# A change to a kernel

A Trainium2 kernel in Tile for eight cores. Each change is traced through the code before it is run; then its result is given, and at the end why.

## The inputs

From the reference program:

~~~python
kernel_name = 'mk_seq_postln_d1_jaxref_r8_ff2d49'
_drawn_inputs = setup_float32
def setup_float32(seed: int=0):
    np.random.seed(seed)
    _w = jnp.asarray
    def _L0_attn_setup():
        import jax, jax.numpy as jnp
        import numpy as np
        B, S, D = (2, 256, 256)
        H, G = (16, 4)
        HD = D // H
        KV = HD * G
        key = jax.random.key(0)
        ks = jax.random.split(key, 5)
        scale = 1.0 / np.sqrt(D)
        return {'x': jax.random.normal(ks[0], (B, S, D), dtype=jnp.float32), 'Wqkv': jax.random.normal(ks[1], (D, D + 2 * KV), dtype=jnp.float32) * scale, 'bqkv': jax.random.normal(ks[2], (D + 2 * KV,), dtype=jnp.float32) * 0.01, 'Wout': jax.random.normal(ks[3], (D, D), dtype=jnp.float32) * scale, 'bout': jax.random.normal(ks[4], (D,), dtype=jnp.float32) * 0.01}
    _L0_attn_in = _L0_attn_setup()
    def _L0_ffn_setup():
        import jax, jax.numpy as jnp
        import numpy as np
        GROUP_SIZE = 64
        def ternary_quant(w_fp32, g=GROUP_SIZE):
            w = w_fp32.astype(jnp.bfloat16)
            w_g = w.reshape(-1, g)
            scale = jnp.clip(jnp.mean(jnp.abs(w_g), axis=-1, keepdims=True), 1e-08, None)
            q = jnp.clip(jnp.round(w_g / scale), -1, 1)
            w_hat = (q * scale).reshape(w.shape)
            return w + jax.lax.stop_gradient(w_hat - w)
        def rms_norm(x):
            eps = jnp.finfo(x.dtype).eps.astype(jnp.float32)
            xf = x.astype(jnp.float32)
            inv = jax.lax.rsqrt(jnp.mean(xf * xf, axis=-1, keepdims=True) + eps)
            return (xf * inv).astype(x.dtype)
        key = jax.random.key(0)
        k1, k2, k3 = jax.random.split(key, 3)
        B, S, D = (2, 256, 256)
        H = 4 * D
        x = jax.random.normal(k1, (B, S, D), dtype=jnp.float32).astype(jnp.bfloat16)
        w_gate_up = jax.random.normal(k2, (2 * H, D), dtype=jnp.float32) * 0.02
        w_proj = jax.random.normal(k3, (D, H), dtype=jnp.float32) * 0.02
        return {'x': x, 'w_gate_up': w_gate_up, 'w_proj': w_proj}
    _L0_ffn_in = _L0_ffn_setup()
    _d = {'L0_attn_x': _L0_attn_in['x'], 'L0_attn_Wqkv': _L0_attn_in['Wqkv'], 'L0_attn_bqkv': _L0_attn_in['bqkv'], 'L0_attn_Wout': _L0_attn_in['Wout'], 'L0_attn_bout': _L0_attn_in['bout'], 'L0_ffn_w_gate_up': _L0_ffn_in['w_gate_up'], 'L0_ffn_w_proj': _L0_ffn_in['w_proj']}
    _x0 = _d['L0_attn_x']
    _d['L0_attn_x'] = jax.random.normal(jax.random.fold_in(jax.random.key(0), 1), (16, 256, 256), dtype=_x0.dtype)
    del _x0
    return _d
def setup_float32(seed=0):
    import zlib
    import numpy as np
    out = dict(_drawn_inputs(seed))
    spreads = {}
    factors = {'L0_attn_bqkv': 5.485, 'L0_attn_bout': 5.462}
    for name, (base, spread) in spreads.items():
        noise = np.random.default_rng([zlib.crc32(name.encode()), seed]).standard_normal(out[name].shape)
        drawn = base * np.exp(spread * noise) if base else spread * noise
        out[name] = jnp.asarray(drawn.astype(out[name].dtype))
    for name, factor in factors.items():
        out[name] = (out[name] * factor).astype(out[name].dtype)
    return out
def setup_inputs():
    return {k: jnp.asarray(v).astype(jnp.bfloat16) for k, v in setup_float32(0).items()}
~~~

## The kernel

This version passes the check below.

~~~python
from contextlib import ExitStack
from concourse import mybir, bass
from concourse.libnrt import ArmIdentity
from concourse.kernels.custom_comms.operand import get_peer_info
ALL = ("core_a", "core_b", "hbm")
BF = mybir.dt.bfloat16
F32 = mybir.dt.float32
ACT = mybir.ActivationFunctionType
ALU = mybir.AluOpType
AX = mybir.AxisListType
ET = mybir.EngineType
MAGIC = 12582912.0
ORDER = """
ident mset D D D D D D trx0 trx1 xe0 D wkp D xe1 wqp1 D bq K0 K1 qsA wqp0 V0 bps D bcol D qsB Ke0 trx3 qmA D
Ke1 Q0 xe3 Ve0 Q3 Qe00 Qe01 qmB K3 qrA V3 Qe31 S0 Ke3 S1 qrB E0 Q1 Qe30 qzB Ve3 V1 qzA trx2 E1 S2 Qe11 wTB
Qe10 D D E2 D Ve1 S3 xe2 wTA weB Q2 wsB E3 weA V2 S4 wsA Qe20 K2 PV00 Qe21 Ve2 E4 Ke2 S5 PV01 E5 S6 N0 D D D D
E6 D A0 S7 Ae0 PV10 E7 B0 S8 L0 D E8 PV11 S9 Lp0 N1 D E9 D S10 D A1 D D Ln0 Ae1 D PV20 E10 B1 C0 S11 L1 S12
E11 Ce0 G01 Lp1 E12 G00 Ln1 PV21 a01 C1 S13 a00 N2 S14 Ce1 D E13 m01 D G03 m00 A2 G02 a03 q01 E14 S15 m03 PV30
q00 D a02 D q03 G10 E15 m02 Ae2 D PV31 q02 v10 B2 a10 N3 G11 L2 A3 Lp2 Y0 Ae3 m10 a11 q10 Ln2 R0 m11 B3 i0 C2
q11 Y1 L3 ip0 Ce2 z0 Lp3 G20 R1 Ln3 a20 G22 v20 i1 zp0 C3 D a22 G21 Ce3 ip1 o0 m22 G30 m20 a21 z1 v21 G23 sd0
a30 q22 G31 q20 m21 a23 m30 G32 zp1 q21 m23 a31 G33 q30 o1 q23 Y2 v31 a33 sd1 m31 a32 m33 R2 m32 q31 q33 Y3
q32 i2 ip2 z2 R3 i3 ip3 zp2 z3 o2 sd2 zp3 o3 sd3
""".split()
ENG = dict(
Ae0="DVE", Ae1="DVE", Ae2="ACT", Ae3="ACT", Ce0="DVE", Ce1="ACT", Ce2="DVE", Ce3="DVE", Ke0="ACT", Ke1="DVE",
Ke2="DVE", Ke3="DVE", Ln0="ACT", Ln1="DVE", Ln2="ACT", Ln3="DVE", Qe00="DVE", Qe01="ACT", Qe10="DVE",
Qe11="DVE", Qe20="DVE", Qe21="DVE", Qe30="DVE", Qe31="ACT", Ve0="DVE", Ve1="DVE", Ve2="ACT", Ve3="DVE",
bcol="ACT", bq="ACT", m10="DVE", m20="Pool", m21="DVE", m31="Pool", o0="ACT", o1="ACT", o2="DVE", o3="DVE",
q00="DVE", q01="Pool", q02="Pool", q03="DVE", q10="Pool", q11="ACT", q20="DVE", q21="ACT", q22="ACT",
q23="DVE", q30="DVE", q31="ACT", q32="ACT", q33="DVE", qmA="Pool", qmB="Pool", qzA="DVE", qzB="Pool",
wkp="Pool", wqp0="ACT", wqp1="Pool", xe0="ACT", xe1="ACT", xe2="DVE", xe3="DVE")
CFG = dict(
mode0='t', nq0=4, late0=0, mode1='s', nq1=2, late1=1, mode2='s', nq2=4, late2=0, mode3='s', nq3=4, late3=0,
ev01=1, ev00=1, ev02=1, ev21=1, ev31=1, ev10=1, ev13=1, ev20=1, ev12=1)
def input_shard_spec():
    return {
        "L0_attn_x": (ALL, None, None),
        "L0_ffn_w_gate_up": (ALL, None),
        "L0_ffn_w_proj": (None, ALL),
    }
def kernel(tc, ins, outs):
    nc = tc.nc
    out = outs[0]
    x, wqkv, bqkv = ins["L0_attn_x"], ins["L0_attn_Wqkv"], ins["L0_attn_bqkv"]
    wout, bout = ins["L0_attn_Wout"], ins["L0_attn_bout"]
    wgu, wpj = ins["L0_ffn_w_gate_up"], ins["L0_ffn_w_proj"]
    phys = {ArmIdentity(k, n=128).logical: k for k in range(128)}
    p0 = ArmIdentity(phys[0], n=128).pa
    sum_incs = sum(get_peer_info(ArmIdentity(phys[r], n=128).pa, p0).peer_dma_mask.bit_count() for r in range(1, 8))
    with ExitStack() as es:
        cp = es.enter_context(tc.sbuf_pool(name="const", bufs=1))
        wk = es.enter_context(tc.sbuf_pool(name="work", bufs=2))
        ptp = es.enter_context(tc.sbuf_pool(name="pt", bufs=8))
        psc = es.enter_context(tc.psum_pool(name="psc", bufs=2))
        psb = es.enter_context(tc.psum_pool(name="psb", bufs=4))
        def T(shape, dt, name):
            return cp.tile(shape, dt, name=name)
        xs = T([128, 4, 256], BF, "xs")
        wq_raw = T([128, 2, 384], BF, "wq_raw")
        wl = T([128, 768], BF, "wl")
        brow = T([1, 384], BF, "brow")
        borow = T([1, 256], BF, "borow")
        wo = T([128, 2, 256], BF, "wo")
        ident = T([128, 128], BF, "ident")
        dz = T([128, 384], BF, "dz")
        wqp = T([128, 2, 16, 32], BF, "wqp")
        wkp = T([128, 2, 4, 32], BF, "wkp")
        ones_row = T([1, 128], BF, "ones_row")
        ones_col = T([128, 1], BF, "ones_col")
        mhalf = T([128, 1], F32, "mhalf")
        bqrow = T([1, 16, 32], BF, "bqrow")
        bkrow = T([1, 4, 32], BF, "bkrow")
        v1 = T([128, 4, 4, 17], BF, "v1")
        warm = T([128, 1], F32, "warm")
        bcol = T([128, 8], F32, "bcol")
        xT = T([128, 4, 2, 128], BF, "xT")
        kT = T([128, 4, 128], BF, "kT")
        qT = T([128, 4, 4, 128], BF, "qT")
        wall = T([128, 8, 768], BF, "wall")
        recv = T([128, 8, 4, 256], BF, "recv")
        wsend = T([128, 768], BF, "wsend")
        wabs = T([128, 12], F32, "wabs")
        wsc = T([128, 12], BF, "wsc")
        wrc = T([128, 12], F32, "wrc")
        wrt = T([128, 12, 64], BF, "wrt")
        wqz = T([128, 12, 64], BF, "wqz")
        cc = es.enter_context(tc.collective(replica_groups=[list(range(8))], shared_outs=[wall[:], recv[:]], sems=6))
        es.enter_context(tc.manual_schedule(engines={ET.PE, ET.Activation, ET.DVE, ET.Pool, ET.SP}))
        V = {"DVE": nc.vector, "Pool": nc.gpsimd}
        def copy(eng, out, in_):
            if eng == "ACT":
                nc.scalar.activation(out=out, in_=in_, func=ACT.Copy)
            else:
                V[eng].tensor_copy(out=out, in_=in_)
        flat3 = lambda t: t.rearrange("p a b -> p (a b)")
        xr = x[:, :, :].rearrange("b (j p) d -> p (b j) d", p=128)
        nc.sync.dma_start(out=xs[:, 0:2, :], in_=xr[:, 0:2, :])
        nc.scalar.dma_start(out=wq_raw[:], in_=wqkv[:, :].rearrange("(k p) n -> p k n", p=128))
        nc.sync.dma_start(out=brow[:], in_=bqkv[:].rearrange("(o n) -> o n", o=1))
        nc.sync.dma_start(out=wl[:, 0:512].rearrange("p (a d) -> p a d", a=2),
                          in_=wgu[:, :].rearrange("(a p) d -> p a d", p=128))
        nc.sync.dma_start(out=wl[:, 512:768].rearrange("p (a d) -> p a d", a=2),
                          in_=wpj[:, :].rearrange("(a p) d -> p a d", p=128))
        nc.sync.dma_start(out=xs[:, 2:4, :], in_=xr[:, 2:4, :])
        nc.sync.dma_start(out=wo[:], in_=wout[:, :].rearrange("(k p) n -> p k n", p=128))
        nc.sync.dma_start(out=borow[:], in_=bout[:].rearrange("(o n) -> o n", o=1))
        slots = {}
        def bank(name, shape, dt=F32):
            if name not in slots:
                slots[name] = psb.tile(shape, dt, name=name, tag="b")
            return slots[name]
        def pair(name):
            if name not in slots:
                slots[name] = psc.tile([128, 2, 512], F32, name=name, tag="sc")
            return slots[name]
        tasks = {}
        def task(name, fn, alloc=None):
            tasks[name] = (fn, alloc)
        def layer(name, alloc=None):
            def deco(fn):
                task(name, fn, alloc)
                return fn
            return deco
        @layer("ident")
        def _():
            nc.gpsimd.memset(ident[:], 1.0)
            nc.gpsimd.affine_select(out=ident[:], in_=ident[:], compare_op=ALU.is_equal, fill=0.0,
                                    base=0, pattern=[[-1, 128]], channel_multiplier=1)
        @layer("mset")
        def _():
            nc.vector.memset(warm[:], 0.0)
            nc.vector.memset(dz[:], 1.0)
            nc.vector.memset(bqrow[:], 0.0)
            nc.vector.memset(bkrow[:], 0.0)
            nc.vector.memset(bkrow[:, :, 16:17], 1.0)
            nc.vector.memset(ones_row[:], 1.0)
            nc.vector.memset(wqp[:, :, :, 16:32], 0.0)
            nc.vector.memset(wkp[:, :, :, 16:32], 0.0)
            nc.vector.memset(v1[:, :, :, 16:17], 1.0)
            nc.vector.memset(ones_col[:], 1.0)
            nc.vector.memset(mhalf[:], -0.5)
            nc.scalar.activation(out=warm[:], in_=warm[:], func=ACT.Exp)
        task("wkp", lambda e: copy(e, wkp[:, :, :, 0:16],
                                   wq_raw[:, :, 256:320].rearrange("p k (g d) -> p k g d", d=16)))
        for k in range(2):
            task(f"wqp{k}", lambda e, k=k: copy(e, wqp[:, k, :, 0:16],
                                                wq_raw[:, k, 0:256].rearrange("p (h d) -> p h d", d=16)))
        @layer("bq")
        def _(e):
            copy(e, bqrow[:, :, 0:16], brow[:, 0:256].rearrange("p (h d) -> p h d", d=16))
            copy(e, bkrow[:, :, 0:16], brow[:, 256:320].rearrange("p (h d) -> p h d", d=16))
        @layer("bps", lambda: bank("bps", [128, 512]))
        def _():
            bps = bank("bps", [128, 512])
            for c in range(4):
                nc.tensor.matmul(bps[:, c:c + 1], lhsT=flat3(bqrow[:, 4 * c:4 * c + 4, :]), rhs=ones_row[:, 0:1],
                                 start=True, stop=True)
            nc.tensor.matmul(bps[:, 4:5], lhsT=flat3(bkrow[:]), rhs=ones_row[:, 0:1], start=True, stop=True)
        task("bcol", lambda e: copy(e, bcol[:, 0:5], slots["bps"][:, 0:5]))
        def projections(u):
            tpn, kpn, qpn, vpn = f"tp{u}", f"kp{u}", f"qp{u}", f"vp{u}"
            @layer(f"trx{u}", lambda: bank(tpn, [128, 2, 128], BF))
            def _():
                tp = bank(tpn, [128, 2, 128], BF)
                for kc in range(2):
                    nc.tensor.transpose(tp[:, kc, :], xs[:, u, kc * 128:(kc + 1) * 128], ident[:])
            task(f"xe{u}", lambda e: copy(e, xT[:, u], slots[tpn][:]))
            @layer(f"K{u}", lambda: bank(kpn, [128, 512]))
            def _():
                kp = bank(kpn, [128, 512])
                for kc in range(2):
                    nc.tensor.matmul(kp[:, 0:128], lhsT=flat3(wkp[:, kc]), rhs=xT[:, u, kc, :],
                                     start=(kc == 0), stop=(kc == 1))
            @layer(f"Ke{u}")
            def _(e):
                if e == "ACT":
                    nc.scalar.activation(out=kT[:, u], in_=slots[kpn][:, 0:128], func=ACT.Identity, bias=bcol[:, 4:5])
                else:
                    nc.vector.tensor_scalar(out=kT[:, u], in0=slots[kpn][:, 0:128], scalar1=bcol[:, 4:5],
                                            scalar2=None, op0=ALU.add)
            @layer(f"Q{u}", lambda: bank(qpn, [128, 512]))
            def _():
                qp = bank(qpn, [128, 512])
                for c in range(4):
                    for kc in range(2):
                        nc.tensor.matmul(qp[:, c * 128:(c + 1) * 128], lhsT=flat3(wqp[:, kc, 4 * c:4 * c + 4, :]),
                                         rhs=xT[:, u, kc, :], start=(kc == 0), stop=(kc == 1))
            def q_evac(e, h):
                qp = slots[qpn]
                if e == "ACT":
                    for c in (2 * h, 2 * h + 1):
                        nc.scalar.activation(out=qT[:, u, c, :], in_=qp[:, c * 128:(c + 1) * 128], func=ACT.Identity,
                                             bias=bcol[:, c:c + 1])
                else:
                    nc.vector.tensor_tensor(
                        out=qT[:, u, 2 * h:2 * h + 2, :],
                        in0=qp[:, h * 256:(h + 1) * 256].rearrange("p (c t) -> p c t", c=2),
                        in1=bcol[:, 2 * h:2 * h + 2].unsqueeze(2).to_broadcast([128, 2, 128]), op=ALU.add)
            task(f"Qe{u}0", lambda e: q_evac(e, 0))
            task(f"Qe{u}1", lambda e: q_evac(e, 1))
            @layer(f"V{u}", lambda: bank(vpn, [128, 512]))
            def _():
                vp = bank(vpn, [128, 512])
                nc.tensor.matmul(vp[:, 0:64], lhsT=ones_row[:], rhs=brow[:, 320:384], start=True, stop=False)
                for kc in range(2):
                    nc.tensor.matmul(vp[:, 0:64], lhsT=xT[:, u, kc, :], rhs=wq_raw[:, kc, 320:384],
                                     start=False, stop=(kc == 1))
            task(f"Ve{u}", lambda e: copy(e, v1[:, u, :, 0:16], slots[vpn][:, 0:64].rearrange("p (g d) -> p g d", d=16)))
        def quant(h, g0, g1):
            n = g1 - g0
            G = slice(g0, g1)
            raw = wl[:].rearrange("p (g e) -> p g e", e=64)[:, G]
            bc = lambda t: t[:, G].unsqueeze(2).to_broadcast([128, n, 64])
            wtn = "wT" + h
            @layer("qs" + h)
            def _():
                nc.vector.tensor_reduce(out=wabs[:, G], in_=raw, axis=AX.X, op=ALU.add, apply_absolute_value=True)
                nc.vector.tensor_scalar(out=wsc[:, G], in0=wabs[:, G], scalar1=1.0 / 64, scalar2=1e-8,
                                        op0=ALU.mult, op1=ALU.max)
                nc.vector.reciprocal(out=wrc[:, G], in_=wsc[:, G])
            task("qm" + h, lambda e: V[e].tensor_tensor(out=wrt[:, G], in0=raw, in1=bc(wrc), op=ALU.mult))
            @layer("qr" + h)
            def _():
                nc.vector.tensor_scalar(out=wrt[:, G], in0=wrt[:, G], scalar1=MAGIC, scalar2=MAGIC,
                                        op0=ALU.add, op1=ALU.subtract)
                nc.vector.tensor_scalar(out=wrt[:, G], in0=wrt[:, G], scalar1=1.0, scalar2=-1.0,
                                        op0=ALU.min, op1=ALU.max)
            task("qz" + h, lambda e: V[e].tensor_tensor(out=wqz[:, G], in0=wrt[:, G], in1=bc(wsc), op=ALU.mult))
            @layer("wT" + h, lambda: bank(wtn, [128, n * 64], BF))
            def _():
                wt = bank(wtn, [128, n * 64], BF)
                wqf = wqz[:].rearrange("p g e -> p (g e)")
                for a in range(2):
                    if h == "A":
                        for kc in range(2):
                            nc.tensor.transpose(wt[:, kc * 256 + a * 128: kc * 256 + a * 128 + 128],
                                                wqf[:, a * 256 + kc * 128: a * 256 + kc * 128 + 128], ident[:])
                    else:
                        nc.tensor.transpose(wt[:, a * 128:(a + 1) * 128], wqf[:, 512 + a * 128: 640 + a * 128], ident[:])
            task("we" + h, lambda: nc.vector.tensor_copy(out=wsend[:, g0 * 64:g1 * 64], in_=slots[wtn][:]))
            @layer("ws" + h)
            def _():
                sem = cc.sems[0 if h == "A" else 5]
                dst, src = wall[:, :, g0 * 64:g1 * 64], wsend[:, g0 * 64:g1 * 64]
                inc = cc.remote_dma_broadcast_einops(dst, src, remote_sem=sem, repeat="R p f -> S p R f")
                cc.wait_inc(sem, inc, acquire=[dst])
        pts = {}
        def attention(i):
            u, gp, kb = i // 4, (i // 2) % 2, i % 2
            b = u // 2
            scn = f"sc{i}"
            @layer(f"S{i}", lambda: pair(scn))
            def _():
                sc = pair(scn)
                for k in range(2):
                    r = slice(32 * (2 * gp + k), 32 * (2 * gp + k) + 32)
                    nc.tensor.matmul(sc[:, k, :], lhsT=kT[r, 2 * b + kb, :], rhs=flat3(qT[r, u]), start=True, stop=True)
            @layer(f"E{i}")
            def _():
                pts[i] = ptp.tile([128, 2, 4, 128], BF, name="pt", tag="pt")
                nc.scalar.activation(out=pts[i][:].rearrange("p i c t -> p (i c t)"), in_=flat3(slots[scn][:]),
                                     func=ACT.Exp, scale=1.0 / 16)
            if kb == 1:
                pvn = f"pv{u}"
                @layer(f"PV{u}{gp}", (lambda: bank(pvn, [128, 16, 17])) if gp == 0 else None)
                def _():
                    pv = bank(pvn, [128, 16, 17])
                    for k in range(2):
                        for c in range(4):
                            for kk in range(2):
                                nc.tensor.matmul(pv[:, 4 * c + 2 * gp + k, :], lhsT=pts[4 * u + 2 * gp + kk][:, k, c, :],
                                                 rhs=v1[:, 2 * b + kk, 2 * gp + k, :], start=(kk == 0), stop=(kk == 1))
        def rsqrt_in(src, mul, eps, tag):
            r = wk.tile([128, 1], F32, name=tag, tag=tag)
            nc.vector.tensor_scalar(out=r[:], in0=src, scalar1=mul, scalar2=eps, op0=ALU.mult, op1=ALU.add)
            return r
        def pow_half(r):
            nc.gpsimd.tensor_tensor(out=r[:], in0=r[:], in1=mhalf[:], op=ALU.pow)
        def ln_stats(src, tag):
            st = wk.tile([128, 6], F32, name="st" + tag, tag="st" + tag)
            nc.vector.bn_stats(out=st[:], in_=src)
            mv = wk.tile([128, 2], F32, name="mv" + tag, tag="mv" + tag)
            nc.vector.bn_aggr(out=mv[:], in_=st[:])
            return mv, rsqrt_in(mv[:, 1:2], 1.0, 1e-5, "r" + tag)
        def ln_apply(e, dst, src, mv, r, tag):
            if e == "ACT":
                nmr = wk.tile([128, 1], F32, name="n" + tag, tag="n" + tag)
                nc.vector.tensor_scalar(out=nmr[:], in0=mv[:, 0:1], scalar1=r[:], scalar2=-1.0, op0=ALU.mult, op1=ALU.mult)
                nc.scalar.activation(out=dst, in_=src, func=ACT.Identity, scale=r[:], bias=nmr[:])
            else:
                nc.vector.tensor_scalar(out=dst, in0=src, scalar1=mv[:, 0:1], scalar2=r[:],
                                        op0=ALU.subtract, op1=ALU.mult)
        def post(u):
            otn, yn, xtn, y2n = f"ot{u}", f"y{u}", f"xt{u}", f"y2{u}"
            st = {}
            x1 = T([128, 256], BF, f"x1_{u}")
            x1T = T([128, 2, 128], BF, f"x1T_{u}")
            @layer(f"N{u}")
            def _():
                pv = slots[f"pv{u}"]
                rs = wk.tile([128, 16, 1], F32, name="rs", tag="rs")
                nc.vector.reciprocal(out=rs[:], in_=pv[:, :, 16:17])
                st["on"] = wk.tile([128, 16, 16], BF, name="on", tag="on")
                nc.vector.tensor_tensor(out=st["on"][:], in0=pv[:, :, 0:16], in1=rs[:].to_broadcast([128, 16, 16]),
                                        op=ALU.mult)
            @layer(f"A{u}", lambda: bank(otn, [128, 2, 128], BF))
            def _():
                ot = bank(otn, [128, 2, 128], BF)
                onf = st["on"][:].rearrange("p h d -> p (h d)")
                for k in range(2):
                    nc.tensor.transpose(ot[:, k, :], onf[:, k * 128:(k + 1) * 128], ident[:])
            @layer(f"Ae{u}")
            def _(e):
                st["oT"] = wk.tile([128, 2, 128], BF, name="oT", tag="oT")
                copy(e, st["oT"][:], slots[otn][:])
            @layer(f"B{u}", lambda: bank(yn, [128, 512]))
            def _():
                y = bank(yn, [128, 512])[:, 0:256]
                nc.tensor.matmul(y, lhsT=ident[:], rhs=xs[:, u, :], start=True, stop=False)
                nc.tensor.matmul(y, lhsT=ones_row[:], rhs=borow[:], start=False, stop=False)
                for k in range(2):
                    nc.tensor.matmul(y, lhsT=st["oT"][:, k, :], rhs=wo[:, k, :], start=False, stop=(k == 1))
            @layer(f"L{u}")
            def _():
                st["a"] = ln_stats(slots[yn][:, 0:256], "a")
            task(f"Lp{u}", lambda: pow_half(st["a"][1]))
            task(f"Ln{u}", lambda e: ln_apply(e, x1[:], slots[yn][:, 0:256], *st["a"], "a"))
            @layer(f"C{u}", lambda: bank(xtn, [128, 2, 128], BF))
            def _():
                xt = bank(xtn, [128, 2, 128], BF)
                for k in range(2):
                    nc.tensor.transpose(xt[:, k, :], x1[:, k * 128:(k + 1) * 128], ident[:])
            task(f"Ce{u}", lambda e: copy(e, x1T[:], slots[xtn][:]))
            mode, nq, late = CFG[f"mode{u}"], CFG[f"nq{u}"], CFG[f"late{u}"]
            w = 1024 // nq
            hT = T([128, 8, 128], BF, f"hT{u}")
            hs = T([128, 8, 128], BF, f"hs{u}")
            def ffn(h):
                gun = f"gu{u}{h}"
                hh = flat3(hT[:, h * 8 // nq:(h + 1) * 8 // nq, :])
                hq = flat3(hs[:, h * 8 // nq:(h + 1) * 8 // nq, :])
                p = {}
                def alloc():
                    if late:
                        t = pair(gun)
                        return t[:, 0, 0:w], t[:, 1, 0:w]
                    if nq == 2:
                        return bank(gun, [128, 512])[:], bank(gun + "u", [128, 512])[:]
                    t = bank(gun, [128, 512])
                    return t[:, 0:w], t[:, w:2 * w]
                @layer(f"G{u}{h}", lambda: (pair(gun) if late else bank(gun, [128, 512])))
                def _():
                    p["gu"] = alloc()
                    for dst, base in zip(p["gu"], (0, 4)):
                        for i in range(8 // nq):
                            c = h * 8 // nq + i
                            for k in range(2):
                                o = k * 256 + (c % 2) * 128
                                nc.tensor.matmul(dst[:, i * 128:(i + 1) * 128], lhsT=wall[:, base + c // 2, o:o + 128],
                                                 rhs=x1T[:, k, :], start=(k == 0), stop=(k == 1))
                @layer(f"a{u}{h}")
                def _():
                    if mode == "t":
                        p["s"] = wk.tile([128, 512], F32, name="th", tag="th")[:, 0:w]
                        nc.scalar.activation(out=p["s"], in_=p["gu"][0], func=ACT.Tanh, scale=0.5)
                    else:
                        p["s"] = wk.tile([128, 512], BF, name="sg", tag="sg")[:, 0:w]
                        nc.scalar.activation(out=p["s"], in_=p["gu"][0], func=ACT.Silu)
                @layer(f"v{u}{h}")
                def _():
                    p["v"] = wk.tile([128, 512], BF, name="uv", tag="uv")[:, 0:w]
                    nc.scalar.activation(out=p["v"], in_=p["gu"][1], func=ACT.Copy)
                @layer(f"m{u}{h}")
                def _(e="DVE"):
                    if mode == "t":
                        nc.vector.scalar_tensor_tensor(out=p["s"], in0=p["s"], scalar=1.0, in1=p["gu"][0],
                                                       op0=ALU.add, op1=ALU.mult)
                    V[e].tensor_tensor(out=hh, in0=p["s"], in1=p.get("v", p["gu"][1]), op=ALU.mult)
                @layer(f"q{u}{h}")
                def _(e):
                    if e == "ACT":
                        nc.scalar.activation(out=hq, in_=hh, func=ACT.Square)
                    else:
                        V[e].tensor_tensor(out=hq, in0=hh, in1=hh, op=ALU.mult)
            for h in range(nq):
                ffn(h)
            @layer(f"Y{u}", lambda: bank(y2n, [128, 512]))
            def _():
                y2 = bank(y2n, [128, 512])
                for c in range(8):
                    nc.tensor.matmul(y2[:, 0:256], lhsT=hT[:, c, :], rhs=wall[:, c, 512:768],
                                     start=(c == 0), stop=(c == 7))
            @layer(f"R{u}")
            def _():
                for c in range(8):
                    nc.tensor.matmul(slots[y2n][:, 256:257], lhsT=hs[:, c, :], rhs=ones_col[:],
                                     start=(c == 0), stop=(c == 7))
            @layer(f"i{u}")
            def _():
                st["i"] = rsqrt_in(slots[y2n][:, 256:257], 1.0 / 1024,
                                   1.1920929e-07 * (4.0 if mode == "t" else 1.0), "ri")
            task(f"ip{u}", lambda: pow_half(st["i"]))
            @layer(f"z{u}")
            def _():
                st["z"] = wk.tile([128, 256], F32, name="z", tag="z")
                nc.vector.scalar_tensor_tensor(out=st["z"][:], in0=slots[y2n][:, 0:256], scalar=st["i"][:],
                                               in1=x1[:], op0=ALU.mult, op1=ALU.add)
                st["b"] = ln_stats(st["z"][:], "b")
            task(f"zp{u}", lambda: pow_half(st["b"][1]))
            task(f"o{u}", lambda e: ln_apply(e, recv[:, 0, u, :], st["z"][:], *st["b"], "b"))
            @layer(f"sd{u}")
            def _():
                sem = cc.sems[1 + u]
                for arm in tc.SwitchCoreId([ET.Pool], n=128):
                    rank = arm.logical % 8
                    if rank == 0:
                        cc.wait_inc(sem, sum_incs, acquire=[recv[:, :, u, :]])
                    else:
                        peer = get_peer_info(arm.pa, ArmIdentity(phys[arm.logical - rank], n=128).pa)
                        cc.remote_dma(recv[:, rank, u, :], recv[:, 0, u, :], remote_sem=sem, pid=peer.peer_pid,
                                      routing_id=peer.peer_routing_id, dma_engine_mask=peer.peer_dma_mask)
                for arm in tc.SwitchCoreId([ET.SP], n=128):
                    if arm.logical % 8 == 0:
                        nc.sync.dma_start(out=outr[:, :, u, :], in_=recv[:, :, u, :])
        outr = out[:, :, :].rearrange("(r b) (j p) d -> p r (b j) d", r=8, p=128)
        for u in range(4):
            projections(u)
            post(u)
        quant("A", 0, 8)
        quant("B", 8, 12)
        for i in range(16):
            attention(i)
        PE_TASKS = ("trx", "K", "Q", "V", "S", "PV", "A", "B", "C", "G", "Y", "R", "wT", "bps")
        PE_SKIP = ("Ke", "Qe", "Ve", "Ae", "Ce")
        is_pe = lambda n: n == "D" or (n.startswith(PE_TASKS) and not n.startswith(PE_SKIP))
        for k, n in enumerate(ORDER):
            if n == "D":
                nxt = next((m for m in ORDER[k + 1:] if m != "D" and is_pe(m)), None)
                alloc = tasks[nxt][1] if nxt else None
                if alloc:
                    t = alloc()
                    ap = t[:]
                    if len(ap.shape) == 3:
                        ap = flat3(ap)
                    if ap.dtype == BF:
                        for j in range(2):
                            nc.tensor.transpose(ap[:, j * 128:(j + 1) * 128], ident[:], ident[:])
                    else:
                        nc.tensor.matmul(ap[:, 0:256], lhsT=dz[:, 0:128], rhs=dz[:, 128:384], start=True, stop=True)
                continue
            fn = tasks[n][0]
            if n in ENG:
                fn(ENG[n])
            else:
                fn()
~~~

## The check

Each version is built for the chip and then run in the instruction-level simulator with its race detector on. The run must end, and the outputs must be finite and agree with the reference within bounds. A version can fail by a data race, a semaphore race, a deadlock, NaN or inf, wrong values, a read of memory that it has not written, or a refusal by the build. The simulator fills memory that was never written with NaN and refuses most reads of bytes that still belong to an earlier tile. Tile gives a tile its slot at its first write; tiles of one tag take their slots in the order in which the code first writes them, while other ready work may be reordered; a deadlock over slots is found when the kernel is built.

## Change 1, to the kernel above

~~~diff
--- before.py
+++ after.py
@@ -11,27 +11,26 @@
 ET = mybir.EngineType
 MAGIC = 12582912.0
 ORDER = """
-ident mset D D D D D D trx0 trx1 xe0 D wkp D xe1 wqp1 D bq K0 K1 qsA wqp0 V0 bps D bcol D qsB Ke0 trx3 qmA D
-Ke1 Q0 xe3 Ve0 Q3 Qe00 Qe01 qmB K3 qrA V3 Qe31 S0 Ke3 S1 qrB E0 Q1 Qe30 qzB Ve3 V1 qzA trx2 E1 S2 Qe11 wTB
-Qe10 D D E2 D Ve1 S3 xe2 wTA weB Q2 wsB E3 weA V2 S4 wsA Qe20 K2 PV00 Qe21 Ve2 E4 Ke2 S5 PV01 E5 S6 N0 D D D D
-E6 D A0 S7 Ae0 PV10 E7 B0 S8 L0 D E8 PV11 S9 Lp0 N1 D E9 D S10 D A1 D D Ln0 Ae1 D PV20 E10 B1 C0 S11 L1 S12
-E11 Ce0 G01 Lp1 E12 G00 Ln1 PV21 a01 C1 S13 a00 N2 S14 Ce1 D E13 m01 D G03 m00 A2 G02 a03 q01 E14 S15 m03 PV30
-q00 D a02 D q03 G10 E15 m02 Ae2 D PV31 q02 v10 B2 a10 N3 G11 L2 A3 Lp2 Y0 Ae3 m10 a11 q10 Ln2 R0 m11 B3 i0 C2
-q11 Y1 L3 ip0 Ce2 z0 Lp3 G20 R1 Ln3 a20 G22 v20 i1 zp0 C3 D a22 G21 Ce3 ip1 o0 m22 G30 m20 a21 z1 v21 G23 sd0
-a30 q22 G31 q20 m21 a23 m30 G32 zp1 q21 m23 a31 G33 q30 o1 q23 Y2 v31 a33 sd1 m31 a32 m33 R2 m32 q31 q33 Y3
-q32 i2 ip2 z2 R3 i3 ip3 zp2 z3 o2 sd2 zp3 o3 sd3
+ident mset wkp wqp1 D D D D D D D D trx0 xe0 trx1 xe1 D D K0 wqp0 V1 bq bps Ve1 Q0 qsA bcol Ke0 Qe00 K1 Q1
+Qe10 Qe01 D S0 Qe11 trx3 xe3 E0 S2 E2 trx2 qmA qrA Ke1 V0 D D S7 E7 xe2 Q2 S4 E4 Ve0 qzA wTA weA wsA V2 S1 E1
+Qe20 Qe21 Q3 Qe30 Qe31 K3 S3 E3 S5 Ke3 PV00 K2 qsB S6 Ke2 PV01 E5 Ve2 E6 qmB N0 V3 S9 E9 PV10 qrB A0 S11 E11
+Ae0 PV11 Ve3 N1 B0 L0 S8 E8 D A1 Ae1 S15 D D B1 E15 qzB wTB S10 S12 Lp0 Ln0 C0 PV20 E10 PV21 Ce0 E12 weB S13
+E13 G00 L1 Lp1 Ln1 C1 wsB S14 E14 N2 A2 Ae2 Ce1 G03 a03 B2 L2 PV30 PV31 G10 N3 G02 m03 A3 Ae3 a00 Lp2 Ln2 C2
+v00 m00 Ce2 q00 G01 a01 B3 L3 Lp3 m01 a02 q03 m02 Ln3 v10 G11 a11 q02 G21 a10 m10 G20 v20 q01 v11 a20 G23 a23
+v23 m23 Y0 R0 i0 ip0 a21 C3 Ce3 m21 G22 a22 v22 m22 q23 q21 G30 z0 m20 m11 q11 G31 Y1 a30 m30 q30 q10 R1 i1
+a31 m31 q31 zp0 o0 q20 q22 Y2 ip1 R2 i2 ip2 Y3 R3 z1 i3 ip3 zp1 z2 zp2 z3 o2 zp3 o3 o1 sd1 sd3 sd2 sd0
 """.split()
 ENG = dict(
-Ae0="DVE", Ae1="DVE", Ae2="ACT", Ae3="ACT", Ce0="DVE", Ce1="ACT", Ce2="DVE", Ce3="DVE", Ke0="ACT", Ke1="DVE",
-Ke2="DVE", Ke3="DVE", Ln0="ACT", Ln1="DVE", Ln2="ACT", Ln3="DVE", Qe00="DVE", Qe01="ACT", Qe10="DVE",
-Qe11="DVE", Qe20="DVE", Qe21="DVE", Qe30="DVE", Qe31="ACT", Ve0="DVE", Ve1="DVE", Ve2="ACT", Ve3="DVE",
-bcol="ACT", bq="ACT", m10="DVE", m20="Pool", m21="DVE", m31="Pool", o0="ACT", o1="ACT", o2="DVE", o3="DVE",
-q00="DVE", q01="Pool", q02="Pool", q03="DVE", q10="Pool", q11="ACT", q20="DVE", q21="ACT", q22="ACT",
-q23="DVE", q30="DVE", q31="ACT", q32="ACT", q33="DVE", qmA="Pool", qmB="Pool", qzA="DVE", qzB="Pool",
-wkp="Pool", wqp0="ACT", wqp1="Pool", xe0="ACT", xe1="ACT", xe2="DVE", xe3="DVE")
+Ae0="DVE", Ae1="DVE", Ae2="DVE", Ae3="DVE", Ce0="ACT", Ce1="DVE", Ce2="DVE", Ce3="DVE", Ke0="ACT", Ke1="DVE",
+Ke2="DVE", Ke3="DVE", Ln0="DVE", Ln1="DVE", Ln2="ACT", Ln3="DVE", Qe00="DVE", Qe01="ACT", Qe10="DVE",
+Qe11="DVE", Qe20="DVE", Qe21="DVE", Qe30="DVE", Qe31="DVE", Ve0="DVE", Ve1="ACT", Ve2="DVE", Ve3="DVE",
+bcol="DVE", bq="DVE", m00="Pool", m10="DVE", m11="DVE", m20="DVE", m22="Pool", m23="DVE", o0="ACT", o1="ACT",
+o2="DVE", o3="DVE", q00="ACT", q01="Pool", q02="Pool", q03="Pool", q10="ACT", q11="DVE", q20="ACT", q21="DVE",
+q22="ACT", q23="ACT", q30="DVE", q31="DVE", qmA="Pool", qmB="Pool", qzA="DVE", qzB="Pool", wkp="Pool",
+wqp0="Pool", wqp1="ACT", xe0="DVE", xe1="DVE", xe2="DVE", xe3="DVE")
 CFG = dict(
-mode0='t', nq0=4, late0=0, mode1='s', nq1=2, late1=1, mode2='s', nq2=4, late2=0, mode3='s', nq3=4, late3=0,
-ev01=1, ev00=1, ev02=1, ev21=1, ev31=1, ev10=1, ev13=1, ev20=1, ev12=1)
+mode0='s', nq0=4, late0=0, mode1='s', nq1=2, late1=1, mode2='s', nq2=4, late2=0, mode3='s', nq3=2, late3=1,
+ev00=1, ev20=1, ev11=1, ev23=1, ev10=1, ev22=1)
 def input_shard_spec():
     return {
         "L0_attn_x": (ALL, None, None),
@@ -262,9 +261,9 @@
                                      func=ACT.Exp, scale=1.0 / 16)
             if kb == 1:
                 pvn = f"pv{u}"
-                @layer(f"PV{u}{gp}", (lambda: bank(pvn, [128, 16, 17])) if gp == 0 else None)
+                @layer(f"PV{u}{gp}", (lambda: bank(pvn, [128, 512])) if gp == 0 else None)
                 def _():
-                    pv = bank(pvn, [128, 16, 17])
+                    pv = bank(pvn, [128, 512])[:, 0:272].rearrange("p (h e) -> p h e", e=17)
                     for k in range(2):
                         for c in range(4):
                             for kk in range(2):
@@ -297,7 +296,7 @@
             x1T = T([128, 2, 128], BF, f"x1T_{u}")
             @layer(f"N{u}")
             def _():
-                pv = slots[f"pv{u}"]
+                pv = slots[f"pv{u}"][:, 0:272].rearrange("p (h e) -> p h e", e=17)
                 rs = wk.tile([128, 16, 1], F32, name="rs", tag="rs")
                 nc.vector.reciprocal(out=rs[:], in_=pv[:, :, 16:17])
                 st["on"] = wk.tile([128, 16, 16], BF, name="on", tag="on")
@@ -437,7 +436,10 @@
             if n == "D":
                 nxt = next((m for m in ORDER[k + 1:] if m != "D" and is_pe(m)), None)
                 alloc = tasks[nxt][1] if nxt else None
-                if alloc:
+                if nxt and nxt.startswith(("PV", "R")) and not alloc:
+                    spare = slots[f"pv{nxt[2]}" if nxt[0] == "P" else f"y2{nxt[1]}"]
+                    nc.tensor.matmul(spare[:, 272:512], lhsT=dz[:, 0:128], rhs=dz[:, 128:368], start=True, stop=True)
+                elif alloc:
                     t = alloc()
                     ap = t[:]
                     if len(ap.shape) == 3:
~~~

### Trace

1. The diff, hunk by hunk.
 - ORDER is rewritten. It sets per-engine issue order for every task, and so the first-write order for tags `b` (4 PSUM slots), `sc` (2 slots of two banks), `pt` (8 slots) and the `wk` tags (2 slots each).
 - ENG is rewritten: `m00` and `m22` move to Pool, `m11`, `m20` and `m23` are on DVE, and `Ce0` is on ACT.
 - CFG: `mode0` becomes `'s'`, so u=0 uses tag `sg` instead of `th`. `nq3=2, late3=1` puts G30 and G31 in pair slots. The `ev..` keys are read by no printed line.
 - PV and N: the `pv{u}` tile becomes [128,512] F32, viewed through columns 0:272 as 16 by 17.
 - The D branch: a new spare matmul into columns 272:512 when the next PE task starts with PV or R and has no alloc.

2. Is the new PV view sound? The tile is 512 fp32, which is 2 KiB and one bank. The view has 16·17 = 272 columns. PV writes `pv[:, 4 * c + 2 * gp + k, :]`: the first index is 0 and the last is 4·3+2+1 = 15, so all 272 columns are written by PV{u}0 and PV{u}1 together. N reads `pv[:, :, 16:17]` and `pv[:, :, 0:16]` of the same view, after both. Closed.

3. Does the spare matmul ever run, and can it clear accumulation bits in a live group? The D entries stand before trx0, K0, S0, S7, A1 and B1. Each of those has an alloc, so the spare branch is never taken in this ORDER. It is dead code here.

4. Is any Pool task given a PSUM operand? GpSimd cannot touch PSUM, as the Trainium skill's PSUM page says. `m00` uses `p.get("v", p["gu"][1])`; v00 precedes m00 in ORDER, so in1 is the SBUF tile `uv` and in0 is `sg` in SBUF. `m22` follows v22. `qmA`, `qmB`, `qzB` and the `q` tasks on Pool read SBUF only. `wkp` and `wqp0` copy SBUF to SBUF. Closed.

5. Does each attention step find its inputs? S7: i=7, so u=1, gp=1, kb=1, and it reads kT[.,1] and qT[.,1]; Ke1, Qe10 and Qe11 stand earlier. PV00 reads pts[0] and pts[1]; E0 and E1 come first. PV01 reads pts 2 and 3, after E2 and E3. For the last, PV31 reads pts 14 and 15; E15 and E14 come first. The `pt` tag: E0, E2, E7, E4, E1, E3, E5, E6 fill eight slots, and E9 is the ninth, after PV00 and PV01 have freed four. Closed.

6. Do the FFN tasks find x1T, wall and their scale? G03 is the first G other than G00; both come after Ce0. G00 stands before wsB in ORDER, but it reads only wall columns 0:512, which wsA fills. With mode 's', m skips the `scalar_tensor_tensor`, and eps in `i0` uses factor 1.0 through the mode test. Consistent.

7. Pair slots for the late layers. G10 and G11 take `sc` slots once the last S pairs are read by E14 and E15. G30 then needs one free: G10 is read by a10 and v10, both before G30. G31 needs G11, read by a11 and v11, both before it. m10 and m11 take `p["v"]`, so they do not hold the pair. This closes without a cycle.

8. Now the two-slot tags in `wk`, since four `sg` users joined. `wk = ... bufs=2`, and `p["s"] = wk.tile([128, 512], BF, name="sg", tag="sg")` is written in `a` by ACT and last read in `m`. Question: does ORDER ever hold more than two `sg` tiles?
 - a03 written, 1 live. m03 frees it before a00.
 - a00 then m00, then a01, then m01, then a02, then m02: 1 live at most.
 - a11 written: live {11}.
 - a10 written: live {11, 10}; m10 frees 10.
 - a20 written: live {11, 20}. Both slots are held.
 - a23 comes next: a third tile with no m20 or m11 in between.

9. Where do m20 and m11 stand? The line reads `a20 G23 a23 / v23 m23 Y0 R0 i0 ip0 a21 C3 Ce3 m21 G22 a22 v22 m22 q23 q21 G30 z0 m20 m11`. ENG gives `m11="DVE"`, `m20="DVE"`, `m23="DVE"`. So DVE's order is m10, ..., m23, i0, ..., z0, m20, m11. a23's first write needs m20 or m11 to finish, so that one of the two slots is released.

10. Could m20 or m11 overtake m23? The kernel opens `tc.manual_schedule(engines={ET.PE, ET.Activation, ET.DVE, ET.Pool, ET.SP})`, which fixes issue on all five engines to the written order. VectorE's queue is strict FIFO, as the Trainium skill's PSUM page states. m23 reads `p["s"]` from a23 and therefore cannot run before it. The chain is: a23 (ACT) waits for a slot, the slot waits for m20 or m11 (DVE), these wait behind m23 (DVE), and m23 waits for a23. Every edge is in the printed lines, so this is a closed cycle.

11. Can a different choice of slot avoid it? Both slots belong to tiles a11 and a20, and each has its only `m` reader after m23. Whichever slot is picked, the cycle remains. Enlarging is not in play, since the tag has 2 buffers for all layers.

12. The `uv` tag repeats the fault. v10 is freed by m10. v20 and v11 are then both written and live until m20 and m11. `v23` is a third `uv` tile with no release between, and m23 reads it as well. So even without `sg` the same cycle closes through `uv`.

13. Does the passing ORDER stay within two? There u=0 used `th`. For `sg` it runs a20, a22, m22, m20, a21, a30, m21, a23, m30, m23, a31, and so on: never three live. That fits the bound that step 8 breaks.

14. PSUM tag `b` near the same place: G20 is released by a20 and v20, G21 is held to m21, G23 follows, then Y0 and C3's tile. With B3's bank freed by Ln3, at most four are held. No separate cycle is seen there.

15. Weighing: the operand rules, the PV view and the attention inputs all close. The cycle of steps 8 to 12 is independent of timing, because every edge is either a data read, a slot release or a fixed engine order. It stands before any output is produced, and a cycle over slots is found when the kernel is built. The forecast is a deadlock, met at a23 for its `sg` slot.

Verdict before the run: it deadlocks (chance of passing: 3 in 100).

### Result

The version deadlocked.

~~~text
concourse.bass_interp.DeadlockException: Deadlock detected!
Tile sg_785 (needed by I-786, InstActivation from kernel.py::367) is waiting for a slot of tag 'sg' (without tag= or offset=, a tile's tag is its name) of pool 'work' (bufs=2); all of that tag's slots are held by sg_745, sg_774.
Tile gu22_817 (needed by I-818, InstMatmult from kernel.py::358) is waiting for a slot of tag 'b' of pool 'psb' (bufs=4); all of that tag's slots are held by gu21_748, gu23_776, xt3_812, y20_790.
If the tiles on a line above must be live at the same time, raise bufs= for their tag or give some of them another tag.
Core 0, ins I-788, InstActivation from kernel.py::371 deadlocked waiting for instruction I-786, InstActivation from kernel.py::367 to start in instruction I-788
Core 0, ins I-789, InstTensorTensor from kernel.py::377 deadlocked waiting for instruction I-788, InstActivation from kernel.py::371 to complete in instruction I-789
Core 0, ins I-789, InstTensorTensor from kernel.py::377 deadlocked waiting for instruction I-786, InstActivation from kernel.py::367 to complete in instruction I-789
Core 0, ins I-808, InstTensorScalarPtr from kernel.py::274 deadlocked waiting for instruction I-789, InstTensorTensor from kernel.py::377 to start in instruction I-808
Core 0, ins I-809, InstTensorTensor from kernel.py::277 deadlocked waiting for instruction I-808, InstTensorScalarPtr from kernel.py::274 to complete in instruction I-809
Core 0, ins I-811, InstActivation from kernel.py::367 deadlocked waiting for instruction I-788, InstActivation from kernel.py::371 to start in instruction I-811
Core 0, ins I-811, InstActivation from kernel.py::367 deadlocked waiting for instruction I-786, InstActivation from kernel.py::367 to start in instruction I-811
Core 0, ins I-815, InstTensorCopy from kernel.py::93 deadlocked waiting for instruction I-808, InstTensorScalarPtr from kernel.py::274 to start in instruction I-815
[cut]
~~~

## Trying a fix

Steps 8 to 12 found it: sg_785 is the tile of a23, sg_745 and sg_774 those of a11 and a20; gu22_817 only queues behind. The same slip is at z3: z1 and z2 hold both `z` slots. One `bufs=3` supplies every third slot and keeps the new ORDER.

~~~diff
--- before.py
+++ after.py
@@ -49,5 +49,5 @@
     with ExitStack() as es:
         cp = es.enter_context(tc.sbuf_pool(name="const", bufs=1))
-        wk = es.enter_context(tc.sbuf_pool(name="work", bufs=2))
+        wk = es.enter_context(tc.sbuf_pool(name="work", bufs=3))
         ptp = es.enter_context(tc.sbuf_pool(name="pt", bufs=8))
         psc = es.enter_context(tc.psum_pool(name="psc", bufs=2))
~~~

At most three `sg` tiles are live (a11, a20, and one of a23, a21, a22), and three `uv` tiles likewise. z1, z2 and z3 need three slots of `z`, `mvb` and `rb`, since o1's DVE part follows z3. The added buffers cost under 8 KiB per partition, in about 100 KiB used. Recounted, tag `b` stays within four and `sc` within two. An unseen numeric or ordering fault is the remaining risk. Chance of passing: 88 in 100.

The patched version passed the check.

The pass confirms that three slots per `work` tag suffice; the patched version was not run on a chip. It cures the fault, adds no order, keeps the whole change and gives up only SBUF space for the third slots. No run tested the `uv` or `z` shortage alone. Matching sg_745 and sg_774 to a11 and a20 is a reading of the code, since the message names no task.

## Why change 1 failed

The rule that decides the case is that a tile whose tag has no free slot waits for a last reader, and here that reader stands later on DVE than an instruction that needs the new tile. The message gives the slot rule, and `manual_schedule` with the new `ORDER` gives the order. Before the change, `bufs=2` was protected by an order that kept at most two `sg` tiles live.

The `z` tag has a further cycle, which no run showed alone. z3 needs the slot of z1 or z2. o2 follows z3 on DVE, and so does the DVE write of `nmr` that o1 needs on ACT.

On a chip. The build stops while the instructions are being ordered, so no program exists and nothing reaches a chip.

The trace in hindsight. The forecast was right, and steps 8 to 10 decided it. Step 12's `uv` cycle is not reached in the failing run, as a23 comes before v23 on ACT; the patched version keeps that order and has three slots, which `uv` needs.

Step 7 is false: "the last S pairs are read by E14 and E15". ORDER ends its S tasks with S13 and S14, read by E13 and E14; S15 comes earlier. The conclusion on pairs is unaffected.

The trace missed the `z` tag, where z1, z2 and z3 need three slots. Step 14's bound of four `b` slots agrees with the message, whose second tile waits only as a consequence of the stopped a23.

To carry over. When a new task order under a manual schedule interleaves layers that share a tag, count the live tiles of every tag at each first write. Then check that the reader which frees a slot does not wait, through the order on an engine or through its own inputs, for an instruction that writes or reads the new tile.
